# Decoder block: banded self-attention, cross-attention, and a routed mixture-of-experts feed-forward

A Trainium2 kernel in raw Bass, and a series of changes to it. Each change is traced through the code, then its result is given.

The kernel runs three stages over 2 batches of 512 tokens, held in `x_sb` as 8 tiles of 128 rows: self-attention on a band of keys, cross-attention over 8 head pairs, and a feed-forward of 32 routed and 2 shared experts. Each engine has its own program; the tensor engine writes PSUM `banks`, the scalar and vector engines evacuate them, gpsimd splits fp32 operands into high and low parts, and sync issues the loads and stores. In the self-attention stage a batch is a loop of 16 units (4 tiles by 4 key heads): `scores`, `exp_unit`, `mask_unit`, `weigh`, then a division by row sums that come from columns of ones in `va`. Several buffers have two slots chosen by unit or tile parity. Semaphores with running counts order the engines, some of them started above 0 by sync's `sem_inc` so that the first waits pass.

## The inputs

The reference program's inputs, by name, type and shape:

~~~text
x: float32 [2, 512, 256]
ctx_512: float32 [2, 1024, 128]
L0_attn_Wq: float32 [256, 256]
L0_attn_Wkv: float32 [128, 256]
L0_attn_Wproj: float32 [256, 256]
L0_xattn_Wq: float32 [256, 1024]
L0_xattn_Wk: float32 [128, 1024]
L0_xattn_Wv: float32 [128, 1024]
L0_xattn_Wo: float32 [1024, 256]
L0_xattn_bo: float32 [256]
L0_ffn_gate_weight: float32 [32, 256]
L0_ffn_e_score_correction_bias: float32 [32]
L0_ffn_experts_gate_up: float32 [32, 256, 256]
L0_ffn_experts_down: float32 [32, 256, 128]
L0_ffn_shared_gate_w: float32 [256, 256]
L0_ffn_shared_up_w: float32 [256, 256]
L0_ffn_shared_down_w: float32 [256, 256]
~~~

## The kernel

This version passes the check below. Parts that the changes do not touch are left out, as marked.

~~~python
from contextlib import ExitStack
import numpy as np
import concourse.bass as bass
from concourse import mybir
ACT = mybir.ActivationFunctionType
ALU = mybir.AluOpType
AX = mybir.AxisListType
F32 = mybir.dt.float32
F32R = mybir.dt.float32r
BF16 = mybir.dt.bfloat16
P = 128
B, T, C = 2, 512, 256
TILES = T // P
NT = B * TILES
KC = C // P
EPS_LN = 1e-5
EPS_NORM = 1e-6
NH, NKV, HD = 16, 4, 16
REP = NH // NKV
QKH = NH + NKV
QKC = QKH * HD
QKV = QKC + NKV * HD
SCALE_A = HD ** -0.5
GW = REP * HD
XH, XD, M, CD = 16, 64, 1024, 128
SCALE_X = XD ** -0.5
PAIRS = XH // 2
UNITS_X = B * PAIRS
QB = T // P
KB = M // P
QKV_X = (KC + 2) * P
WPAIR = QKV_X + C
CTX_PIECE = B * M // NT
JOBS = 5
NE, NI, GROUPS, TOP_GROUPS, TOP_K, ROUTE_SCALE, SHARED = 32, 128, 8, 4, 6, 2.5, 2
GS = NE // GROUPS
EXPERTS = NE + SHARED
WEXP = KC * 2 * NI + C
PARTS = 3
NONE, TAKEN = -1e30, 1e30
def mk_decoder(nc, ins, out):
    ctx = ExitStack()
    stage_a = ExitStack()
    with ctx:
        def sb(name, shape, dt, stack=ctx):
            return stack.enter_context(nc.sbuf_tensor(name, shape, dt))
        def sem(name):
            return ctx.enter_context(nc.semaphore(name))
        banks = ctx.enter_context(nc.psum_tensor("banks", [P, 8, 512], F32))
# ... lines 50 to 62 left out
        ctx_l = sb("ctx_l", [P, B * M], F32R)
        def sa(name, shape, dt):
            return sb(name, shape, dt, stage_a)
        wqkv = sa("wqkv", [P, KC, QKV], F32)
# ... lines 67 to 81 left out
        qn = sa("qn", [P, QKH, HD], F32)
        ra = sa("ra", [P, QKH, HD], F32)
        rb = sa("rb", [P, QKH, HD], F32)
        hl = sa("hl", [P, 2, QKH, 4, HD], F32R)
        qT = sa("qT", [64, 2, NH, P], F32R)
        kT = sa("kT", [64, TILES, NKV, P], F32R)
        va = sa("va", [P, TILES, NKV, REP, 2 * GW], F32)
        E = sa("E", [P, 2, 2, REP, P], F32)
        y = sa("y", [P, 2, KC, P], F32)
        ri = sa("ri", [GW, P], F32)
        yh = sa("yh", [P, KC, P], F32R)
        yl = sa("yl", [P, KC, P], F32R)
        ctxT = sa("ctxT", [P, B * M], F32)
        stage_a.close()
        stage_b = ExitStack()
        def sx(name, shape, dt):
            return sb(name, shape, dt, stage_b)
        wx_h = sx("wx_h", [P, QKV_X], F32R)
        wx_l = sx("wx_l", [P, QKV_X], F32R)
# ... lines 101 to 128 left out
        def sf(name, shape, dt):
            return sb(name, shape, dt, stage_f)
# ... lines 131 to 165 left out
        YF_BANK, G_BANK, C_BANK, U_BANK = 0, 4, 6, 7
        L_BANKS = (C_BANK, G_BANK + 1)
        S_BANK, PT_BANK, O_BANK, MISC = 0, 4, 6, 7
        Y_BANK, R_BANK = 0, 4
# ... lines 170 to 247 left out
        wa_in = sem("wa_in")
        const_in = sem("const_in")
        ident_ok = sem("ident_ok")
        ones_ok = sem("ones_ok")
        wa_hi = sem("wa_hi")
        wa_ok = sem("wa_ok")
        wp_ok = sem("wp_ok")
        ra_ok = sem("ra_ok")
        v_placed = sem("v_placed")
        var_ok = sem("var_ok")
        sqrt_ok = sem("sqrt_ok")
        rope_b = sem("rope_b")
        dve_step = sem("dve_step")
        xn_ok = sem("xn_ok")
        xT_ps = sem("xT_ps")
        xh_ok = sem("xh_ok")
        xl_ok = sem("xl_ok")
        qkv_ps = sem("qkv_ps")
        qkv_ok = sem("qkv_ok")
# ... lines 267 to 286 left out
        UNITS = TILES * NKV
        def ahead(b, t):
            return b * TILES + t + 2 if t + 2 < TILES else (b + 1) % B * TILES + t + 2 - TILES
        def place(unit, name):
            order = ("k0", "k1", "v0", "v1", "q") if isinstance(unit, int) and unit == 0 else ("q", "k0", "k1", "v0", "v1")
            return unit * JOBS + order.index(name)
        def halves(unit, name):
            order = {"k0": 0, "k1": 2, "q": 4} if isinstance(unit, int) and unit == 0 else {"q": 0, "k0": 4, "k1": 6}
            return unit * 8 + order[name]
        block = ctx.enter_context(nc.Block())
        @block.sync
        def _(sp):
            sp.dma_start(x_sb[:], ins["x"].rearrange("b (t p) c -> p (b t) c", p=P)).then_inc(x_in, 16)
            sp.dma_start(wqkv[:], ins["wqkv"].rearrange("(k p) n -> p k n", p=P)).then_inc(wa_in, 16)
            sp.dma_start(wp[:], ins["wp"].rearrange("(k p) n -> p k n", p=P)).then_inc(wa_in, 16)
            sp.dma_start(cosv[:], ins["cosv"].rearrange("(t p) d -> p t d", p=P)).then_inc(const_in, 16)
            sp.dma_start(sinv[:], ins["sinv"].rearrange("(t p) d -> p t d", p=P)).then_inc(const_in, 16)
            sp.dma_start(mask[:], ins["mask"]).then_inc(const_in, 16)
            sp.sem_inc(o_free, 1)
            sp.sem_inc(o_sum, 2)
            sp.sem_inc(ss_ok, TILES)
            sp.sem_inc(pv_done, 2)
            sp.sem_inc(y_ok, 2)
            sp.sem_inc(nTl2_ok, 4)
            sp.sem_inc(nTl3_ok, 4)
            sp.dma_start(ctxT[:], ins["ctxT"]).then_inc(ctx_in, 16)
            def load_pair(pair):
                sp.dma_start(wraw[:, bass.ds(pair % 2, 1), :].rearrange("p o n -> p (o n)"),
                             ins["wx"][bass.ds(pair, 1)].rearrange("o p n -> p (o n)")).then_inc(wx_in, 16)
            sp.dma_start(wraw[:, 0], ins["wx"][0]).then_inc(wx_in, 16)
            sp.wait_ge(wx_in, 16)
            sp.dma_start(wraw[:, 1], ins["wx"][1]).then_inc(wx_in, 16)
            sp.wait_ge(x1_ok, NT)
            sp.dma_start(bo2[:], ins["bo2"]).then_inc(bo_in, 16)
            with sp.Fori(0, PAIRS - 2) as p:
                sp.wait_ge(wx_used, p + 1)
                sp.wait_ge(wx_in, p * 16 + 32)
                load_pair(p + 2)
            sp.wait_ge(x2_ok, B)
            sp.dma_start(wg[:], ins["wg"].rearrange("(k p) e -> p k e", p=P)).then_inc(gate_in, 16)
            sp.dma_start(ebias[:], ins["ebias"].partition_broadcast(P)).then_inc(gate_in, 16)
            sp.dma_start(sel[:], ins["sel"]).then_inc(gate_in, 16)
            for j in range(2):
                sp.dma_start(wf_raw[:, j], ins["wf"][j]).then_inc(wf_in[j], 16)
            with sp.Fori(1, EXPERTS // 2) as i:
                for j in range(2):
                    sp.wait_ge(wf_ok, i * 2 + j - 1)
                    sp.dma_start(wf_raw[:, j], ins["wf"][bass.ds(i * 2 + j, 1)].rearrange("o p n -> p (o n)"))\
                        .then_inc(wf_in[j], 16)
            o_v = out.rearrange("b (t p) c -> p (b t) c", p=P)
            for r in range(NT // 2):
                sp.wait_ge(y_fin, r + 1)
                sp.dma_start(o_v[:, 2 * r:2 * r + 2], y_out[:, 2 * r:2 * r + 2]).then_inc(out_done, 16)
            sp.wait_ge(out_done, 16 * (NT // 2))
        @block.gpsimd
        def _(pool):
            pool.memset(ident[:], 0.0).then_inc(ident_ok, 1)
            pool.wait_ge(ident_ok, 1)
            pool.affine_select(out=ident[:], in_=ident[:], compare_op=ALU.not_equal, fill=1.0, base=0,
                               pattern=[[-1, P]], channel_multiplier=1).then_inc(ident_ok, 1)
            pool.memset(va[:], 0.0).then_inc(ones_ok, 1)
            pool.wait_ge(ones_ok, 1)
            for r in range(REP):
                pool.memset(va[:, :, :, r, GW + r * HD:GW + (r + 1) * HD], 1.0).then_inc(ones_ok, 1)
            pool.wait_ge(wa_in, 32)
            pool.tensor_copy(wqkv_h[:], wqkv[:]).then_inc(wa_hi, 1)
            pool.wait_ge(wa_hi, 1)
            pool.tensor_tensor(wqkv_l[:], wqkv[:], wqkv_h[:].bitcast(F32), ALU.subtract).then_inc(wa_ok, 1)
            pool.tensor_copy(wp_h[:], wp[:]).then_inc(wa_hi, 1)
            pool.wait_ge(wa_hi, 2)
            pool.tensor_tensor(wp_l[:], wp[:], wp_h[:].bitcast(F32), ALU.subtract).then_inc(wp_ok, 1)
            pool.wait_ge(const_in, 48)
            def rotate(f, t):
                if not (isinstance(f, int) and f == 0):
                    pool.wait_ge(hl_ok, f * 2)
                pool.wait_ge(qn_ok, f + 1)
                pool.sem_inc(pool_go, 1)
                for half in range(2):
                    lo, hi = (0, HD // 2) if half == 0 else (HD // 2, HD)
                    src = slice(HD // 2, HD) if half == 0 else slice(0, HD // 2)
                    pool.tensor_tensor(rb[:, :, lo:hi], qn[:, :, src],
                                       sinv[:, t % TILES, lo:hi].unsqueeze(1).broadcast_to([P, QKH, HD // 2]),
                                       ALU.mult).then_inc(rope_b, 1)
                pool.wait_ge(rope_b, f * 2 + 2)
                pool.wait_ge(ra_ok, f + 1)
                pool.tensor_tensor(rb[:], ra[:], rb[:], ALU.add).then_inc(r_ok, 1)
                pool.wait_ge(r_ok, f + 1)
                pool.wait_ge(hi_ok, f + 1)
                for heads_, los, his in ((slice(0, NH), slice(2, 4), slice(0, 2)), (slice(NH, QKH), slice(1, 4, 2), slice(0, 4, 2))):
                    raw = rb[:, heads_].unsqueeze(2).broadcast_to([P, heads_.stop - heads_.start, 2, HD])
                    pool.tensor_tensor(hl[:, t % 2, heads_, los, :], raw, hl[:, t % 2, heads_, his, :].bitcast(F32),
                                       ALU.subtract).then_inc(hl_ok, 1)
# ... lines 379 to 395 left out
            psteps = [0]
            def split(h_out, l_out, raw, base, ready, waits):
                for s_, v_ in waits:
                    pool.wait_ge(s_, v_)
                pool.sem_inc(pool_go, 1)
                psteps[0] += 1
                pool.tensor_copy(h_out, raw).then_inc(pool_step, 1)
                pool.wait_ge(pool_step, base + psteps[0])
                pool.sem_inc(pool_go, 1)
                pool.tensor_tensor(l_out, raw, h_out.bitcast(F32), ALU.subtract).then_inc(*ready)
            def raw_w(pair, lo, hi):
                slot = bass.ds(pair % 2, 1) if not isinstance(pair, int) else slice(pair % 2, pair % 2 + 1)
                return wraw[:, slot, lo:hi].rearrange("p o n -> p (o n)")
            QK = (KC + 1) * P
            def split_wqk(pair, base, waits):
                split(wx_h[:, 0:QK], wx_l[:, 0:QK], raw_w(pair, 0, QK), base, (wqk_ok, 1), waits)
            def split_wv(pair, base, waits):
                split(wx_h[:, QK:], wx_l[:, QK:], raw_w(pair, QK, QKV_X), base, (wv_ok, 1), waits)
            def split_wo(pair, base):
                slot = bass.ds(pair, 1) if not isinstance(pair, int) else slice(pair, pair + 1)
                wh, wl = (w[:, slot, :].rearrange("p o n -> p (o n)") for w in (wo_h, wo_l))
# ... lines 417 to 419 left out
            def double_q(unit, b):
# ... lines 421 to 426 left out
                pool.wait_ge(q_ok, unit + 1)
            def split_v(unit, b, a, base):
                half = v_hl[:, b, 4 * a:4 * a + 4]
                split(half[:, :, :, 0], half[:, :, :, 1], v_raw[:, a].rearrange("p (k h d) -> p k h d", k=4, h=2), base,
# ... lines 431 to 433 left out
            def add_o(head, h, unit):
# ... lines 435 to 437 left out
                dst = o_all[rows, bass.ds(unit, 1) if not isinstance(unit, int) else slice(unit, unit + 1), :]\
                    .rearrange("p o n -> p (o n)")
                pool.tensor_tensor(dst, dst, o_low[rows], ALU.add).then_inc(o_sum, 1)
                pool.wait_ge(o_sum, head + 3)
            split_wqk(0, 0, [(wx_in, 16)])
# ... lines 443 to 449 left out
            PER_PAIR = 7
# ... lines 451 to 472 left out
                split_v(unit + 1, 1, a, end_base)
            add_o(unit * 2 + 1, 1, unit)
            for h in range(2):
                add_o(unit * 2 + 2 + h, h, unit + 1)
            with pool.Fori(0, PAIRS // 2) as i:
                for j in range(4):
                    pool.wait_ge(onh_ok, i * 4 + j + 1)
                    pool.tensor_tensor(on_l[:, j], on[:, j], on_h[:, j].bitcast(F32), ALU.subtract).then_inc(onl_ok, 1)
            pool.wait_ge(x2_ok, B)
            pool.memset(identb[:], 0.0).then_inc(f_const, 1)
            pool.wait_ge(f_const, 1)
            pool.affine_select(out=identb[:], in_=identb[:], compare_op=ALU.not_equal, fill=1.0, base=0,
                               pattern=[[-1, P]], channel_multiplier=1).then_inc(f_const, 1)
            pool.memset(zrow[:], 0.0).then_inc(f_const, 1)
            pool.wait_ge(gate_in, 48)
            pool.tensor_copy(wg_h[:], wg[:]).then_inc(wg_hi, 1)
            pool.wait_ge(wg_hi, 1)
            pool.tensor_tensor(wg_l[:], wg[:], wg_h[:].bitcast(F32), ALU.subtract).then_inc(wg_ok, 1)
            def split_expert(j, e):
                pool.tensor_copy(wf_h[:, j], wf_raw[:, j]).then_inc(wf_step, 1)
                pool.wait_ge(wf_step, e + 1)
                pool.tensor_tensor(wf_l[:, j], wf_raw[:, j], wf_h[:, j].bitcast(F32), ALU.subtract).then_inc(wf_ok, 1)
# ... lines 495 to 498 left out
                for j in range(2):
                    e = i * 2 + j
                    pool.wait_ge(wf_in[j], i * 16 + 16)
                    pool.wait_ge(d_ps, i * 4 + 2 * j - 2)
                    pool.sem_inc(pool_go, 1)
                    split_expert(j, e)
        @block.scalar
        def _(act):
            def copy_yh(b, t):
                act.wait_ge(y_ok, b * UNITS + (t + 1) * NKV + 2)
                if t:
                    act.wait_ge(proj_ps, b * TILES + t)
                act.activation(yh[:], y[:, t % 2], ACT.Copy).then_inc(yh_ok, 1)
            act.wait_ge(var_ok, 1)
            act.activation(sd[:], ve[:], ACT.Sqrt).then_inc(sqrt_ok, 1)
            with act.Fori(0, B) as b:
                def copy_xh(t):
                    act.wait_ge(xT_ps, b * TILES + t + 1)
                    act.activation(xh[:, :, t * P:(t + 1) * P],
                                   banks[:, t % 2, 0:C].rearrange("p (k n) -> p k n", k=KC),
                                   ACT.Copy).then_inc(xh_ok, 1)
                def copy_qkv(t):
                    act.wait_ge(qkv_ps, b * TILES + t + 1)
# ... lines 522 to 535 left out
            def high_heads(f, t):
                act.wait_ge(r_ok, f + 1)
                act.activation(hl[:, t % 2, 0:NH, 0:2, :], rb[:, 0:NH].unsqueeze(2).broadcast_to([P, NH, 2, HD]), ACT.Copy)
                act.activation(hl[:, t % 2, NH:QKH, 0:4:2, :], rb[:, NH:QKH].unsqueeze(2).broadcast_to([P, NKV, 2, HD]),
                               ACT.Copy).then_inc(hi_ok, 1)
            def place_v(tile, t):
                tile = slice(tile, tile + 1) if isinstance(tile, int) else bass.ds(tile, 1)
                for r in range(REP):
                    last = act.activation(va[:, t % TILES, :, r, r * HD:(r + 1) * HD],
                                          qkv[:, tile, QKC:QKV].rearrange("p o (g d) -> p (o g) d", g=NKV), ACT.Copy)
                last.then_inc(v_placed, 1)
            def even_heads(f, t, k):
                act.wait_ge(qkT_ps, f * 3 + k + 1)
                src = banks[0:64, 2, :].rearrange("p (h n) -> p h n", n=P)
                if k < 2:
                    act.activation(qT[:, t % 2, 8 * k:8 * k + 8:2], src, ACT.Copy).then_inc(even_ok, 1)
                else:
                    act.activation(kT[:, t % TILES, 0:NKV:2], src[:, 0:NKV // 2], ACT.Copy).then_inc(even_ok, 1)
            def exp_unit(unit, n):
                act.wait_ge(s_ps, unit + 1)
                act.wait_ge(pv_done, unit + 1)
                k0 = 0 if n // NKV else 1
                r = 4 + 2 * (n % 2)
                act.activation(E[:, n % 2, k0:2], banks[:, r + k0:r + 2, :].rearrange("p a (h n) -> p a h n", n=P),
                               ACT.Exp, scale=SCALE_A).then_inc(exp_ok, 1)
            act.wait_ge(ones_ok, REP + 1)
            for f in range(2):
                place_v(f, f)
            high_heads(0, 0)
            for k in range(3):
                even_heads(0, 0, k)
            high_heads(1, 1)
            with act.Fori(0, B) as b:
                exp_unit(b * UNITS, 0)
                for n in range(UNITS):
                    t, g = n // NKV, n % NKV
                    if n + 1 < UNITS:
                        exp_unit(b * UNITS + n + 1, n + 1)
                    if g < 3:
                        even_heads(b * TILES + t + 1, t + 1, g)
                    if g == 1:
                        place_v(ahead(b, t), t + 2)
                    if g == 2 and t >= 1:
                        copy_yh(b, t - 1)
                    if g == 3:
                        high_heads(b * TILES + t + 2, t + 2)
                copy_yh(b, TILES - 1)
            def turn_out(i, ps, ok):
                for j in range(4):
                    act.wait_ge(ps, i * 4 + j + 1)
                    act.activation(nT_h[:, :, bass.ds((i * 4 + j) * P, P)],
                                   banks[:, j, 0:C].rearrange("p (k n) -> p k n", k=KC), ACT.Copy).then_inc(ok, 1)
            def high_q(unit, b):
                act.wait_ge(misc_ps, place(unit, "q") + 1)
# ... lines 590 to 599 left out
            def copy_v(unit, a):
                act.wait_ge(misc_ps, place(unit, f"v{a}") + 1)
                if not (isinstance(unit, int) and unit == 0):
                    act.wait_ge(v_ok, unit * 2 - 1 + a)
                act.activation(v_raw[:, a], banks[:, MISC], ACT.Copy).then_inc(misc_out, 1)
            def exp_x(head, h, q):
                act.wait_ge(max_ok, head * QB + q + 1)
                act.activation(probs[:, h, q], banks[:, S_BANK + 2 * (q % 2):S_BANK + 2 * (q % 2) + 2]
                               .rearrange("p a n -> p (a n)"), ACT.Exp, bias=nmax[:, h * QB + q:h * QB + q + 1],
                               accum_out=sums[:, bass.ds(head * QB + q, 1)]).then_inc(ex_ok, 1)
            def high_p(head, kb):
                act.wait_ge(pT_ps, head * KB + kb + 1)
                act.activation(pT_h[:, kb % 4], banks[:, PT_BANK + kb % 2], ACT.Copy).then_inc(pTh_ok, 1)
            def copy_o(head, h, unit):
                act.wait_ge(o_ps, head + 1)
                rows = slice(64 * h, 64 * h + 64)
                act.activation(o_all[rows, bass.ds(unit, 1), :].rearrange("p o n -> p (o n)"), banks[0:64, O_BANK], ACT.Copy)
                act.wait_ge(o_sum, head + 1)
                act.activation(o_low[rows], banks[64:P, O_BANK], ACT.Copy).then_inc(o_free, 1)
            def half(unit, b, h, jobs, scored):
                head = unit * 2 + h
# ... lines 621 to 632 left out
            high_k(0, 0, 0)
            act.wait_ge(var2_ok, 1)
            act.activation(sd[:], ve[:], ACT.Sqrt).then_inc(sqrt2_ok, 1)
            high_k(0, 0, 1)
            copy_v(0, 0)
# ... lines 638 to 651 left out
            def spread_sums(unit, j):
                act.activation(rexp[:, j].rearrange("p q (h d) -> p q h d", h=2),
                               rsum[:, bass.ds(unit, 1)].rearrange("p o h q -> p q (o h)").unsqueeze(3)
                               .broadcast_to([P, QB, 2, XD]), ACT.Copy).then_inc(rexp_ok, 1)
            def high_on(unit, j):
                act.wait_ge(on_ok, unit + 1)
                act.activation(on_h[:, j], on[:, j], ACT.Copy).then_inc(onh_ok, 1)
            for j in range(4):
                spread_sums(j, j)
# ... lines 661 to 664 left out
            for j in range(4):
                high_on(UNITS_X - 4 + j, j)
            act.wait_ge(var3_ok, 1)
            act.activation(sd[:], ve[:], ACT.Sqrt).then_inc(sqrt3_ok, 1)
            with act.Fori(0, NT // 4) as i:
                turn_out(i, nT3_ps, nTh3_ok)
            def silu(n, c):
                act.wait_ge(g_ps, n + 1)
                act.activation(sg[:, c], banks[:, G_BANK + c], ACT.Silu).then_inc(sg_ok, 1)
            def high_h(n, c):
                act.wait_ge(hid_ok, n + 1)
                act.activation(hid_h[:, c], hid[:, c], ACT.Copy).then_inc(hh_ok, 1)
            for c in range(2):
                act.wait_ge(lg_ps, c + 1)
                act.activation(lgT[:, c * 512:(c + 1) * 512], banks[0:NE, L_BANKS[c]], ACT.Copy).then_inc(lgT_ok, 1)
            act.wait_ge(lgN_ps, 1)
            act.activation(sc[:], banks[:, C_BANK, 0:NT * NE].rearrange("p (t e) -> p t e", e=NE), ACT.Sigmoid)\
                .then_inc(sc_ok, 1)
            silu(0, 0)
            for m in range(4):
                silu(m + 1, (m + 1) % 2)
                high_h(m, m % 2)
                if m == 2:
                    act.wait_ge(combT_ps, 1)
                    act.activation(combT[:], banks[0:PARTS * NE, C_BANK].bitcast(BF16), ACT.Copy).then_inc(combT_ok, 1)
            with act.Fori(1, EXPERTS // 2 - 1) as i:
                for m in range(4):
# ... lines 692 to 699 left out
            for r in range(2):
                act.activation(yT[:, r], banks[:, YF_BANK + r], ACT.Copy).then_inc(yT_a, 1)
        @block.vector
        def _(dve):
            def add_x1(dve, b, t):
                dve.wait_ge(proj_ps, b * TILES + t + 1)
                xt = x_sb[:, bass.ds(b * TILES + t, 1), :].rearrange("p o c -> p (o c)")
                dve.tensor_tensor(xt, banks[:, 3, 0:C], xt, ALU.add).then_inc(x1_ok, 1)
            steps = [0]
            def step(ins_, base=0):
                steps[0] += 1
                ins_.then_inc(dve_step, 1)
                dve.wait_ge(dve_step, base + steps[0])
            dve.wait_ge(x_in, 16)
            for t in range(NT):
# ... lines 715 to 727 left out
            with dve.Fori(0, B) as b:
                def norm_x(t):
                    dve.tensor_scalar(xn[:, t % 2], x_sb[:, bass.ds(b * TILES + t, 1), :].rearrange("p o c -> p (o c)"),
                                      mv[:, bass.ds(b * TILES + t, 1), 0], rstd[:, bass.ds(b * TILES + t, 1)],
                                      ALU.subtract, ALU.mult).then_inc(xn_ok, 1)
                def low_x(t):
                    dve.wait_ge(xh_ok, b * TILES + t + 1)
                    dve.tensor_tensor(xl[:, :, t * P:(t + 1) * P],
                                      banks[:, t % 2, 0:C].rearrange("p (k n) -> p k n", k=KC),
                                      xh[:, :, t * P:(t + 1) * P].bitcast(F32), ALU.subtract).then_inc(xl_ok, 1)
                def sum_squares(t):
                    dve.wait_ge(qkv_ok, b * TILES + t + 1)
                    dve.tensor_reduce(ss[:, bass.ds((b * TILES + t) * QKH, QKH)],
                                      sq[:, t].rearrange("p (h d) -> p h d", d=HD), AX.X, ALU.add).then_inc(ss_ok, 1)
# ... lines 742 to 759 left out
            step(dve.reciprocal(s0[:], s1[:]))
            dve.wait_ge(const_in, 48)
            def norm_heads(f, tile):
                if not isinstance(f, int) or f:
                    dve.wait_ge(r_ok, f)
                one = slice(tile, tile + 1) if isinstance(tile, int) else bass.ds(tile, 1)
                dve.tensor_tensor(qn[:], qkv[:, one, 0:QKC].rearrange("p o (h d) -> p (o h) d", d=HD),
                                  s0[:, bass.ds(tile * QKH, QKH)].unsqueeze(2).broadcast_to([P, QKH, HD]),
                                  ALU.mult).then_inc(qn_ok, 1)
            def cosine(f, t):
                dve.wait_ge(qn_ok, f + 1)
                dve.tensor_tensor(ra[:], qn[:], cosv[:, t % TILES].unsqueeze(1).broadcast_to([P, QKH, HD]),
                                  ALU.mult).then_inc(ra_ok, 1)
            def odd_heads(f, t, k):
                dve.wait_ge(qkT_ps, f * 3 + k + 1)
                src = banks[64:P, 2, :].rearrange("p (h n) -> p h n", n=P)
                if k < 2:
                    dve.tensor_copy(qT[:, t % 2, 8 * k + 1:8 * k + 8:2], src).then_inc(odd_ok, 1)
                else:
                    dve.tensor_copy(kT[:, t % TILES, 1:NKV:2], src[:, 0:NKV // 2]).then_inc(odd_ok, 1)
            for f in range(2):
                norm_heads(f, f)
                cosine(f, f)
            for k in range(3):
                odd_heads(0, 0, k)
            first = steps[0]
            PER_BATCH = UNITS
            with dve.Fori(0, B) as b:
                steps[0] = 0
                base = b * PER_BATCH + first
                def mask_unit(n):
                    k0 = 0 if n // NKV else 1
                    dve.wait_ge(exp_ok, b * UNITS + n + 1)
                    dve.tensor_tensor(E[:, n % 2, k0:2], E[:, n % 2, k0:2],
                                      mask[:, k0:2, :].unsqueeze(2).broadcast_to([P, 2 - k0, REP, P]),
                                      ALU.mult).then_inc(mask_ok, 1)
                def norm_y(n):
                    t, g = n // NKV, n % NKV
                    dve.wait_ge(pv_done, b * UNITS + n + 3)
                    dve.wait_ge(y_ok, b * UNITS + n + 2)
                    step(dve.reciprocal(ri[:], banks[GW:2 * GW, n % 2, 0:P]), base)
                    dve.tensor_tensor(y[GW * (g % 2):GW * (g % 2) + GW, t % 2, g // 2], banks[0:GW, n % 2, 0:P], ri[:],
                                      ALU.mult).then_inc(y_ok, 1)
                def low_y(t):
                    dve.wait_ge(yh_ok, b * TILES + t + 1)
                    dve.wait_ge(y_ok, b * UNITS + (t + 1) * NKV + 2)
                    dve.tensor_tensor(yl[:], y[:, t % 2], yh[:].bitcast(F32), ALU.subtract).then_inc(yl_ok, 1)
                def measure(t):
                    dve.wait_ge(x1_ok, b * TILES + t + 1)
                    tt = b * TILES + t
                    dve.bn_stats(stats[:, bass.ds(tt, 1), :].rearrange("p o s -> p (o s)"),
                                 x_sb[:, bass.ds(tt, 1), :].rearrange("p o c -> p (o c)")).then_inc(stats_ok, 1)
                mask_unit(0)
                for n in range(UNITS):
                    t, g = n // NKV, n % NKV
                    if n + 1 < UNITS:
                        mask_unit(n + 1)
                    if g < 3:
                        odd_heads(b * TILES + t + 1, t + 1, g)
                    norm_y(n)
                    if g == 0:
                        norm_heads(b * TILES + t + 2, ahead(b, t))
                    if g == 1:
                        cosine(b * TILES + t + 2, t + 2)
                    if n >= NKV and n % NKV == 1:
                        low_y(n // NKV - 1)
                        if n >= 2 * NKV:
                            measure(n // NKV - 2)
                    if n >= NKV and n % NKV == 3:
                        add_x1(dve, b, n // NKV - 1)
                low_y(TILES - 1)
                add_x1(dve, b, TILES - 1)
                measure(TILES - 2)
                measure(TILES - 1)
                assert steps[0] == PER_BATCH, steps
            def spread(done, var_sem, sqrt_sem, base, measured=False, meanwhile=None):
                for s_, v_ in done:
                    dve.wait_ge(s_, v_)
                if not measured:
                    for t in range(NT):
                        last = dve.bn_stats(stats[:, t, :], x_sb[:, t, :])
                    step(last, base)
                for t in range(NT):
                    last = dve.bn_aggr(mv[:, t, :], stats[:, t, :])
                step(last, base)
                dve.tensor_scalar(ve[:], mv[:, :, 1], EPS_LN, None, ALU.add).then_inc(var_sem, 1)
                if meanwhile:
                    meanwhile()
                dve.wait_ge(sqrt_sem, 1)
                step(dve.reciprocal(sr[:], sd[:]), base)
                step(dve.tensor_tensor(sr[:], sr[:], ve[:], ALU.mult), base)
                step(dve.tensor_tensor(sd[:], sd[:], sr[:], ALU.add), base)
                step(dve.tensor_scalar(sd[:], sd[:], 0.5, None, ALU.mult), base)
                step(dve.reciprocal(rstd[:], sd[:]), base)
            def norm_turn(i, xn_, ok, hi, lo):
                for j in range(4):
                    tt = i * 4 + j
                    dve.tensor_scalar(xn_[:, j], x_sb[:, bass.ds(tt, 1), :].rearrange("p o c -> p (o c)"),
                                      mv[:, bass.ds(tt, 1), 0], rstd[:, bass.ds(tt, 1)],
                                      ALU.subtract, ALU.mult).then_inc(ok, 1)
                for j in range(4):
                    tt = i * 4 + j
                    dve.wait_ge(hi, tt + 1)
                    dve.tensor_tensor(nT_l[:, :, bass.ds(tt * P, P)],
                                      banks[:, j, 0:C].rearrange("p (k n) -> p k n", k=KC),
                                      nT_h[:, :, bass.ds(tt * P, P)].bitcast(F32), ALU.subtract).then_inc(lo, 1)
            def low_q(unit, b):
                for h in range(2):
                    rows = slice(64 * h, 64 * h + 64)
                    dve.wait_ge(mh_ok, halves(unit, "q") + 2 * h + 2)
                    dve.scalar_tensor_tensor(q_ll[rows, b, h], banks[rows, MISC], SCALE_X, q_hh[rows, b, h].bitcast(F32),
                                             ALU.mult, ALU.subtract).then_inc(misc_out if h else half_out, 1)
                dve.wait_ge(misc_out, place(unit, "q") + 1)
                dve.sem_inc(qlo_ok, 1)
            def low_k(unit, b, c):
                cols = slice(c * 512, c * 512 + 512)
                for h in range(2):
                    rows, other = slice(64 * h, 64 * h + 64), slice(64 - 64 * h, P - 64 * h)
                    dve.wait_ge(mh_ok, halves(unit, f"k{c}") + h + 1)
                    last = dve.tensor_tensor(k_st[other, b, h, cols], banks[rows, MISC], k_st[rows, b, h, cols].bitcast(F32),
                                             ALU.subtract)
                last.then_inc(misc_out, 1)
            def max_x(head, h, q):
                dve.wait_ge(sx_ps, head * QB + q + 1)
                dve.tensor_reduce(nmax[:, h * QB + q:h * QB + q + 1],
                                  banks[:, S_BANK + 2 * (q % 2):S_BANK + 2 * (q % 2) + 2]
                                  .rearrange("p a n -> p (a n)"), AX.X, ALU.max, negate=True).then_inc(max_ok, 1)
            def low_p(head, kb):
                dve.wait_ge(pTh_ok, head * KB + kb + 1)
                dve.tensor_tensor(pT_l[:, kb % 4], banks[:, PT_BANK + kb % 2], pT_h[:, kb % 4].bitcast(F32),
                                  ALU.subtract).then_inc(pTl_ok, 1)
# ... lines 891 to 894 left out
                        max_x(head + 1, 1 - h, kb // 2)
                    low_p(head, kb)
                    if jobs and h == 0 and kb in (1, 3, 5):
                        if kb == 1:
                            low_q(unit + 1, 1 - b)
                        else:
                            low_k(unit + 1, 1 - b, kb // 2 - 1)
                if begun:
                    max_x(head + 2, h, 0)
            end_a = first + B * PER_BATCH
            steps[0] = 0
            spread([(stats_ok, NT)], var2_ok, sqrt2_ok, end_a, measured=True, meanwhile=lambda: low_k(0, 0, 0))
            low_k(0, 0, 1)
            with dve.Fori(0, NT // 4) as i:
                norm_turn(i, xn2, xn2_ok, nTh2_ok, nTl2_ok)
            low_q(0, 0)
            for q in range(QB):
                max_x(0, 0, q)
            max_x(1, 1, 0)
            with dve.Fori(0, PAIRS - 1) as p:
                for b in range(B):
# ... lines 916 to 920 left out
            dve.wait_ge(ex_ok, 2 * UNITS_X * QB)
            dve.reciprocal(rsum[:].rearrange("p u h q -> p (u h q)"), sums[:]).then_inc(rs_ok, 1)
            dve.wait_ge(o_sum, 2 * UNITS_X + 2)
            with dve.Fori(0, PAIRS // 2) as i:
                for j in range(4):
                    unit = i * 4 + j
                    dve.wait_ge(rT_ps, unit + 1)
                    dve.tensor_tensor(on[:, j], banks[:, R_BANK + j],
                                      o_all[:, bass.ds(unit, 1), :].rearrange("p o n -> p (o n)"),
                                      ALU.mult).then_inc(on_ok, 1)
            for b in range(B):
                dve.wait_ge(y_used, UNITS_X - 1 + b)
                xt = x_sb[:, b * TILES:(b + 1) * TILES, :].rearrange("p t c -> p (t c)")
                dve.tensor_tensor(xt, banks[:, Y_BANK + 2 * b:Y_BANK + 2 * b + 2].rearrange("p a n -> p (a n)"), xt, ALU.add)\
                    .then_inc(x2_ok, 1)
            spread([(x2_ok, B)], var3_ok, sqrt3_ok, end_a)
            with dve.Fori(0, NT // 4) as i:
                norm_turn(i, xn3, xn3_ok, nTh3_ok, nTl3_ok)
            base_f = end_a
            def weigh_gate(n, c):
                dve.wait_ge(sg_ok, n + 1)
                dve.wait_ge(c_ps, n + 1 - 2 * SHARED)
                dve.tensor_tensor(gc[:, c], banks[:, C_BANK], sg[:, c], ALU.mult).then_inc(gc_ok, 1)
            def hidden(n, c):
                dve.wait_ge(u_ps, n + 1)
                if isinstance(n, int) and n < 2 * SHARED:
                    dve.wait_ge(sg_ok, n + 1)
                    dve.tensor_tensor(hid[:, c], banks[:, U_BANK], sg[:, c], ALU.mult).then_inc(hid_ok, 1)
                else:
                    dve.wait_ge(gc_ok, n + 1 - 2 * SHARED)
                    dve.tensor_tensor(hid[:, c], banks[:, U_BANK], gc[:, c], ALU.mult).then_inc(hid_ok, 1)
                dve.wait_ge(hh_ok, n + 1)
                dve.tensor_tensor(hid_l[:, c], hid[:, c], hid_h[:, c].bitcast(F32), ALU.subtract).then_inc(hlo_ok, 1)
# ... lines 954 to 1007 left out
        def _(pe):
            pe.wait_ge(ident_ok, 2)
            with pe.Fori(0, B) as b:
                def turn_x(t):
# ... lines 1012 to 1042 left out
            def scores(f, t, g):
                if g == 0:
                    pe.wait_ge(even_ok, f * 3 + 3)
                    pe.wait_ge(odd_ok, f * 3 + 3)
                for j, kt in ((0, t - 1), (1, t)):
                    if kt >= 0:
                        mm = pe.matmul(banks[:, 4 + 2 * (g % 2) + j, :], kT[:, kt, g],
                                       qT[:, t % 2, REP * g:REP * (g + 1)], start=True, stop=True)
                mm.then_inc(s_ps, 1)
            def weigh(b, n):
                t, g = n // NKV, n % NKV
                pe.wait_ge(mask_ok, b * UNITS + n + 1)
                pe.wait_ge(y_ok, b * UNITS + n + 1)
                tiles = [(j, kt) for j, kt in ((0, t - 1), (1, t)) if kt >= 0]
                for j, kt in tiles:
                    for r in range(REP):
                        mm = pe.matmul(banks[:, n % 2, 0:P], va[:, kt, g, r], E[:, n % 2, j, r, :],
                                       start=((j, r) == (tiles[0][0], 0)), stop=((j, r) == (1, REP - 1)))
                mm.then_inc(pv_done, 1)
            def project_y(b, t):
                pe.wait_ge(yl_ok, b * TILES + t + 1)
                if t:
                    pe.wait_ge(x1_ok, b * TILES + t)
                three_products(pe, banks[:, 3, 0:C],
                               [(yh[:, k, :], yl[:, k, :], wp_h[:, k, :], wp_l[:, k, :]) for k in range(KC)])\
                    .then_inc(proj_ps, 1)
            for k in range(3):
                turn_heads(0, 0, k)
            pe.wait_ge(v_placed, 2)
            pe.wait_ge(wp_ok, 1)
            scores(0, 0, 0)
            with pe.Fori(0, B) as b:
                for n in range(UNITS):
                    t, g = n // NKV, n % NKV
                    f = b * TILES + t
                    if g < 3:
                        scores(f, t, g + 1)
                        turn_heads(f + 1, t + 1, g)
                    else:
                        scores(f + 1, (t + 1) % TILES, 0)
                    if g == 0:
                        pe.wait_ge(v_placed, f + 1)
                    weigh(b, n)
                    if n >= NKV and g == 2:
                        project_y(b, t - 1)
                project_y(b, TILES - 1)
            pe.wait_ge(x1_ok, NT)
            def turn(i, xn_, xn_sem, ps, lo):
                for j in range(4):
                    pe.wait_ge(xn_sem, i * 4 + j + 1)
                    pe.wait_ge(lo, i * 4 + j + 1)
# ... lines 1094 to 1096 left out
            def begin(job):
                if not (isinstance(job, int) and job == 0):
                    pe.wait_ge(misc_out, job)
            def pair_cols(block):
                return slice(block * P, (block + 1) * P)
# ... lines 1102 to 1156 left out
                def score_next(q):
                    if scored:
                        score(head + 1, unit + h, b if h == 0 else nb, 1 - h, q)
# ... lines 1160 to 1201 left out
            def turn_sums(unit, j):
                pe.wait_ge(rexp_ok, unit + 1)
                for q in range(QB):
                    mm = pe.transpose(banks[:, R_BANK + j, q * P:(q + 1) * P], rexp[:, j, q], ident[:])
                mm.then_inc(rT_ps, 1)
# ... lines 1207 to 1231 left out
            for c in range(2):
# ... lines 1233 to 1239 left out
                mm.then_inc(lg_ps, 1)
            pe.wait_ge(f_const, 3)
            for r in range(4):
                pe.matmul(banks[:, YF_BANK + r], zrow[:, 0:P], zrow[:], start=True, stop=False, skip_group_check=True)
            def turn_logits():
                for t in range(NT):
                    mm = pe.transpose(banks[:, C_BANK, t * NE:(t + 1) * NE], lgT[:, t * P:(t + 1) * P],
                                      ident[0:NE, 0:NE])
                mm.then_inc(lgN_ps, 1)
# ... lines 1249 to 1327 left out
def band_mask():
    key, query = np.arange(P)[:, None], np.arange(P)[None, :]
    return np.stack([key > query, key <= query], axis=1).astype(np.float32)
def pair_weights(wq, wk, wv, wo):
    q = wq.reshape(KC, P, PAIRS, P).transpose(2, 1, 0, 3).reshape(PAIRS, P, KC * P)
    k = wk.reshape(P, PAIRS, P).transpose(1, 0, 2)
    v = wv.reshape(P, PAIRS, P).transpose(1, 0, 2)
    return np.concatenate([q, k, v, wo.reshape(PAIRS, P, C)], axis=2)
# ... lines 1336 to 1341 left out
def selectors():
    one = np.equal(np.arange(PARTS * NE)[:, None] % NE, np.arange(NE)[None, :])
    return np.repeat(one, P, axis=1).astype(np.dtype("bfloat16"))
def kernel(**inputs):
# ... lines 1346 to 1366 left out
    ins = {k: nc.dram_tensor(f"{k}_dram", v.shape, mybir.dt.from_np(v.dtype), kind="ExternalInput").ap()
           for k, v in arrays.items()}
    out = nc.dram_tensor("out_dram", (B, T, C), F32, kind="ExternalOutput").ap()
# ... lines 1370 to 1373 left out
~~~

## The check

Each version is built for the chip and then run in the instruction-level simulator with its race detector on. The run must end, and the outputs must be finite and agree with the reference within bounds. A version can fail by a data race (a PSUM bank conflict among them), a semaphore race, a deadlock, NaN or inf, wrong values, a read of memory that it has not written, or a refusal by the build. The simulator fills memory that was never written with NaN and refuses most reads of bytes that still belong to an earlier tile.

## Change 1, to the kernel above

~~~diff
--- before.py
+++ after.py
@@ -344,6 +344,10 @@
             pool.wait_ge(ident_ok, 1)
             pool.affine_select(out=ident[:], in_=ident[:], compare_op=ALU.not_equal, fill=1.0, base=0,
                                pattern=[[-1, P]], channel_multiplier=1).then_inc(ident_ok, 1)
+            pool.memset(identb[:], 0.0).then_inc(ident_ok, 1)
+            pool.wait_ge(ident_ok, 3)
+            pool.affine_select(out=identb[:], in_=identb[:], compare_op=ALU.not_equal, fill=1.0, base=0,
+                               pattern=[[-1, P]], channel_multiplier=1).then_inc(ident_ok, 1)
             pool.memset(va[:], 0.0).then_inc(ones_ok, 1)
             pool.wait_ge(ones_ok, 1)
             for r in range(REP):
@@ -355,7 +359,7 @@
             pool.tensor_copy(wp_h[:], wp[:]).then_inc(wa_hi, 1)
             pool.wait_ge(wa_hi, 2)
             pool.tensor_tensor(wp_l[:], wp[:], wp_h[:].bitcast(F32), ALU.subtract).then_inc(wp_ok, 1)
-            pool.wait_ge(const_in, 48)
+            pool.wait_ge(const_in, 64)
             def rotate(f, t):
                 if not (isinstance(f, int) and f == 0):
                     pool.wait_ge(hl_ok, f * 2)
@@ -479,10 +483,6 @@
                     pool.wait_ge(onh_ok, i * 4 + j + 1)
                     pool.tensor_tensor(on_l[:, j], on[:, j], on_h[:, j].bitcast(F32), ALU.subtract).then_inc(onl_ok, 1)
             pool.wait_ge(x2_ok, B)
-            pool.memset(identb[:], 0.0).then_inc(f_const, 1)
-            pool.wait_ge(f_const, 1)
-            pool.affine_select(out=identb[:], in_=identb[:], compare_op=ALU.not_equal, fill=1.0, base=0,
-                               pattern=[[-1, P]], channel_multiplier=1).then_inc(f_const, 1)
             pool.memset(zrow[:], 0.0).then_inc(f_const, 1)
             pool.wait_ge(gate_in, 48)
             pool.tensor_copy(wg_h[:], wg[:]).then_inc(wg_hi, 1)
~~~

The building of `identb` moves to the start of the gpsimd program, counted on `ident_ok` instead of `f_const`, and gpsimd's wait on `const_in` goes from 48 to 64. Two things are to be checked: whether the increments of `const_in` and `f_const` still reach every count waited for, and whether the bytes of `identb` belong to no other live buffer from its early write to its last read.

The sync program, printed whole, loads `cosv[:]`, `sinv[:]` and `mask[:]`, each with `.then_inc(const_in, 16)`: 3 x 16 = 48. The vector engine's `dve.wait_ge(const_in, 48)` fits that total. `pool.wait_ge(const_in, 64)` asks for 16 more, so gpsimd stops there. `f_const` falls short as well: two of its three increments are gone, and `pe.wait_ge(f_const, 3)` would see 1. That wait stands in the expert stage, behind `pe.wait_ge(x1_ok, NT)`, so `const_in` is met first.

The early writes to `identb` stand among gpsimd's first instructions, where earlier they stood behind `pool.wait_ge(x2_ok, B)`. The declaration of `identb` is not among the lines printed, so its bytes cannot be placed here; the expert stage that the old position served is not reached, and the counts by themselves stop the run.

`rotate` comes after the blocked wait and holds `.then_inc(r_ok, 1)`, so `r_ok` stays 0. `norm_heads(1, 1)` waits for 1 on the vector engine, and `high_heads(0, 0)` waits for 1 on the scalar engine. `even_heads` follows `high_heads(0, 0)`, so `scores(0, 0, 0)` never sees `even_ok` at 3. No tile reaches `add_x1`, and sync waits on `x1_ok` for 8.

Verdict: it deadlocks.

Result: the version deadlocked.

~~~text
DeadlockException: Deadlock detected!
simulate(): machine quiescent with 25 timeline(s) still parked — deadlock:
  core 0 I-168: parked on SemWait { wait: SyncWait { sync_type: semaphore, id: 180, ant_name: Some("const_in"), wait_mode: sem_ge_imm, wait_value: Some(64), wait_reg: None }, receive_overhead_ns: 8 }
  core 0 I-1992: parked on SemWait { wait: SyncWait { sync_type: semaphore, id: 201, ant_name: Some("r_ok"), wait_mode: sem_ge_imm, wait_value: Some(1), wait_reg: None }, receive_overhead_ns: 7 }
  core 0 I-1994: parked on DeviceAcquire { device: Engine { engine: DVE, component: WAIT_STAGE }, role: OTHER, parts: DeviceParts { mask: 65535, mode: 0 } }
  core 0 I-1996: parked on DeviceAcquire { device: Engine { engine: DVE, component: WAIT_STAGE }, role: OTHER, parts: DeviceParts { mask: 65535, mode: 0 } }
[cut]
~~~

## Change 2, to the kernel above

~~~diff
--- before.py
+++ after.py
@@ -88,7 +88,7 @@
         va = sa("va", [P, TILES, NKV, REP, 2 * GW], F32)
         E = sa("E", [P, 2, 2, REP, P], F32)
         y = sa("y", [P, 2, KC, P], F32)
-        ri = sa("ri", [GW, P], F32)
+        rowsum = sa("rowsum", [P, 2, KC, P], F32)
         yh = sa("yh", [P, KC, P], F32R)
         yl = sa("yl", [P, KC, P], F32R)
         ctxT = sa("ctxT", [P, B * M], F32)
@@ -254,6 +254,8 @@
         wp_ok = sem("wp_ok")
         ra_ok = sem("ra_ok")
         v_placed = sem("v_placed")
+        rec_ok = sem("rec_ok")
+        yn_ok = sem("yn_ok")
         var_ok = sem("var_ok")
         sqrt_ok = sem("sqrt_ok")
         rope_b = sem("rope_b")
@@ -505,7 +507,7 @@
         @block.scalar
         def _(act):
             def copy_yh(b, t):
-                act.wait_ge(y_ok, b * UNITS + (t + 1) * NKV + 2)
+                act.wait_ge(yn_ok, (b * TILES + t + 1) * KC)
                 if t:
                     act.wait_ge(proj_ps, b * TILES + t)
                 act.activation(yh[:], y[:, t % 2], ACT.Copy).then_inc(yh_ok, 1)
@@ -558,6 +560,12 @@
                 r = 4 + 2 * (n % 2)
                 act.activation(E[:, n % 2, k0:2], banks[:, r + k0:r + 2, :].rearrange("p a (h n) -> p a h n", n=P),
                                ACT.Exp, scale=SCALE_A).then_inc(exp_ok, 1)
+            def copy_out(unit, n):
+                t, g = n // NKV, n % NKV
+                act.wait_ge(pv_done, unit + 3)
+                rows = slice(GW * (g % 2), GW * (g % 2) + GW)
+                act.activation(rowsum[rows, t % 2, g // 2], banks[GW:2 * GW, n % 2, 0:P], ACT.Copy)
+                act.activation(y[rows, t % 2, g // 2], banks[0:GW, n % 2, 0:P], ACT.Copy).then_inc(y_ok, 1)
             act.wait_ge(ones_ok, REP + 1)
             for f in range(2):
                 place_v(f, f)
@@ -782,27 +790,22 @@
                 cosine(f, f)
             for k in range(3):
                 odd_heads(0, 0, k)
-            first = steps[0]
-            PER_BATCH = UNITS
             with dve.Fori(0, B) as b:
-                steps[0] = 0
-                base = b * PER_BATCH + first
                 def mask_unit(n):
                     k0 = 0 if n // NKV else 1
                     dve.wait_ge(exp_ok, b * UNITS + n + 1)
                     dve.tensor_tensor(E[:, n % 2, k0:2], E[:, n % 2, k0:2],
                                       mask[:, k0:2, :].unsqueeze(2).broadcast_to([P, 2 - k0, REP, P]),
                                       ALU.mult).then_inc(mask_ok, 1)
-                def norm_y(n):
-                    t, g = n // NKV, n % NKV
-                    dve.wait_ge(pv_done, b * UNITS + n + 3)
-                    dve.wait_ge(y_ok, b * UNITS + n + 2)
-                    step(dve.reciprocal(ri[:], banks[GW:2 * GW, n % 2, 0:P]), base)
-                    dve.tensor_tensor(y[GW * (g % 2):GW * (g % 2) + GW, t % 2, g // 2], banks[0:GW, n % 2, 0:P], ri[:],
-                                      ALU.mult).then_inc(y_ok, 1)
+                def divide(t, k):
+                    count = (b * TILES + t) * KC + k + 1
+                    dve.wait_ge(y_ok, b * UNITS + t * NKV + 2 * k + 4)
+                    dve.reciprocal(rowsum[:, t % 2, k], rowsum[:, t % 2, k]).then_inc(rec_ok, 1)
+                    dve.wait_ge(rec_ok, count)
+                    dve.tensor_tensor(y[:, t % 2, k], y[:, t % 2, k], rowsum[:, t % 2, k], ALU.mult).then_inc(yn_ok, 1)
                 def low_y(t):
                     dve.wait_ge(yh_ok, b * TILES + t + 1)
-                    dve.wait_ge(y_ok, b * UNITS + (t + 1) * NKV + 2)
+                    dve.wait_ge(yn_ok, (b * TILES + t + 1) * KC)
                     dve.tensor_tensor(yl[:], y[:, t % 2], yh[:].bitcast(F32), ALU.subtract).then_inc(yl_ok, 1)
                 def measure(t):
                     dve.wait_ge(x1_ok, b * TILES + t + 1)
@@ -816,7 +819,10 @@
                         mask_unit(n + 1)
                     if g < 3:
                         odd_heads(b * TILES + t + 1, t + 1, g)
-                    norm_y(n)
+                    if g == 0 and t >= 1:
+                        divide(t - 1, 1)
+                    if g == 2:
+                        divide(t, 0)
                     if g == 0:
                         norm_heads(b * TILES + t + 2, ahead(b, t))
                     if g == 1:
@@ -827,11 +833,11 @@
                             measure(n // NKV - 2)
                     if n >= NKV and n % NKV == 3:
                         add_x1(dve, b, n // NKV - 1)
+                divide(TILES - 1, 1)
                 low_y(TILES - 1)
                 add_x1(dve, b, TILES - 1)
                 measure(TILES - 2)
                 measure(TILES - 1)
-                assert steps[0] == PER_BATCH, steps
             def spread(done, var_sem, sqrt_sem, base, measured=False, meanwhile=None):
                 for s_, v_ in done:
                     dve.wait_ge(s_, v_)
@@ -901,9 +907,7 @@
                             low_k(unit + 1, 1 - b, kb // 2 - 1)
                 if begun:
                     max_x(head + 2, h, 0)
-            end_a = first + B * PER_BATCH
-            steps[0] = 0
-            spread([(stats_ok, NT)], var2_ok, sqrt2_ok, end_a, measured=True, meanwhile=lambda: low_k(0, 0, 0))
+            spread([(stats_ok, NT)], var2_ok, sqrt2_ok, 0, measured=True, meanwhile=lambda: low_k(0, 0, 0))
             low_k(0, 0, 1)
             with dve.Fori(0, NT // 4) as i:
                 norm_turn(i, xn2, xn2_ok, nTh2_ok, nTl2_ok)
@@ -933,10 +937,10 @@
                 xt = x_sb[:, b * TILES:(b + 1) * TILES, :].rearrange("p t c -> p (t c)")
                 dve.tensor_tensor(xt, banks[:, Y_BANK + 2 * b:Y_BANK + 2 * b + 2].rearrange("p a n -> p (a n)"), xt, ALU.add)\
                     .then_inc(x2_ok, 1)
-            spread([(x2_ok, B)], var3_ok, sqrt3_ok, end_a)
+            spread([(x2_ok, B)], var3_ok, sqrt3_ok, 0)
             with dve.Fori(0, NT // 4) as i:
                 norm_turn(i, xn3, xn3_ok, nTh3_ok, nTl3_ok)
-            base_f = end_a
+            base_f = 0
             def weigh_gate(n, c):
                 dve.wait_ge(sg_ok, n + 1)
                 dve.wait_ge(c_ps, n + 1 - 2 * SHARED)
~~~

Normalisation of `y` moves from `norm_y` per unit to `divide` per pair of units, with a new `copy_out` defined to move PSUM into `y` and `rowsum`. Two things are to be checked: whether `y_ok` receives an increment per unit for `weigh` and `divide` to wait on, and whether the `dve_step` targets in `spread` equal the increments made once the bases are 0.

`sp.sem_inc(y_ok, 2)` starts `y_ok` at 2. The per-unit increment stood in `norm_y`, which the diff removes; its replacement is the `.then_inc(y_ok, 1)` inside `copy_out`. The diff adds only the definition. The scalar engine's batch loop, printed whole, calls `exp_unit`, `even_heads`, `place_v`, `copy_yh` and `high_heads`. No unit adds to `y_ok`, which stays at 2.

In the batch loop no `step` call remains, and `steps[0]` is no longer reset. The old `first` was the count at loop entry, so base 0 plus the running `steps[0]` in `spread` equals the increments made. That place holds.

`weigh(0, 0)` asks `y_ok` for 1 and `weigh(0, 1)` for 2; both pass. `weigh(0, 2)` asks for 3 and stops the tensor engine. On the vector engine `divide(0, 0)`, at unit 2, asks for 0 + 0 + 0 + 4 = 4 and stops. The scalar engine, at unit 3, enters `exp_unit` for unit 4 and wants `s_ps` at 5; that `scores` call follows `weigh(0, 2)`. No engine can move.

Verdict: it deadlocks.

Result: the version deadlocked.

~~~text
DeadlockException: Deadlock detected!
simulate(): machine quiescent with 24 timeline(s) still parked — deadlock:
  The program has branches, so an instruction said to be still to come may never run.
  Core 0: PE is stuck at I-3453 (Matmult, kernel.py:1063): y_ok (Sem213) is 2 and must be >= 3. Everything found on this core that adds to it has run; SP I-62 (EventSemaphore, just before kernel.py:314) is the last in program order.
  Core 0: DVE is stuck at I-2069 (Reciprocal, kernel.py:803): y_ok (Sem213) is 2 and must be >= 4. Everything found on this core that adds to it has run; SP I-62 (EventSemaphore, just before kernel.py:314) is the last in program order.
  Core 0: PL is stuck at I-211 (TensorTensor
~~~

## Change 3, to the kernel above

~~~diff
--- before.py
+++ after.py
@@ -88,7 +88,7 @@
         va = sa("va", [P, TILES, NKV, REP, 2 * GW], F32)
         E = sa("E", [P, 2, 2, REP, P], F32)
         y = sa("y", [P, 2, KC, P], F32)
-        ri = sa("ri", [GW, P], F32)
+        rowsum = sa("rowsum", [P, 2, KC, P], F32)
         yh = sa("yh", [P, KC, P], F32R)
         yl = sa("yl", [P, KC, P], F32R)
         ctxT = sa("ctxT", [P, B * M], F32)
@@ -254,6 +254,8 @@
         wp_ok = sem("wp_ok")
         ra_ok = sem("ra_ok")
         v_placed = sem("v_placed")
+        rec_ok = sem("rec_ok")
+        yn_ok = sem("yn_ok")
         var_ok = sem("var_ok")
         sqrt_ok = sem("sqrt_ok")
         rope_b = sem("rope_b")
@@ -505,7 +507,7 @@
         @block.scalar
         def _(act):
             def copy_yh(b, t):
-                act.wait_ge(y_ok, b * UNITS + (t + 1) * NKV + 2)
+                act.wait_ge(yn_ok, (b * TILES + t + 1) * KC)
                 if t:
                     act.wait_ge(proj_ps, b * TILES + t)
                 act.activation(yh[:], y[:, t % 2], ACT.Copy).then_inc(yh_ok, 1)
@@ -558,6 +560,12 @@
                 r = 4 + 2 * (n % 2)
                 act.activation(E[:, n % 2, k0:2], banks[:, r + k0:r + 2, :].rearrange("p a (h n) -> p a h n", n=P),
                                ACT.Exp, scale=SCALE_A).then_inc(exp_ok, 1)
+            def copy_out(unit, n):
+                t, g = n // NKV, n % NKV
+                act.wait_ge(pv_done, unit + 3)
+                rows = slice(GW * (g % 2), GW * (g % 2) + GW)
+                act.activation(rowsum[rows, t % 2, g // 2], banks[GW:2 * GW, n % 2, 0:P], ACT.Copy)
+                act.activation(y[rows, t % 2, g // 2], banks[0:GW, n % 2, 0:P], ACT.Copy).then_inc(y_ok, 1)
             act.wait_ge(ones_ok, REP + 1)
             for f in range(2):
                 place_v(f, f)
@@ -573,9 +581,10 @@
                         exp_unit(b * UNITS + n + 1, n + 1)
                     if g < 3:
                         even_heads(b * TILES + t + 1, t + 1, g)
+                    copy_out(b * UNITS + n, n)
                     if g == 1:
                         place_v(ahead(b, t), t + 2)
-                    if g == 2 and t >= 1:
+                    if g == 1 and t >= 1:
                         copy_yh(b, t - 1)
                     if g == 3:
                         high_heads(b * TILES + t + 2, t + 2)
@@ -782,27 +791,22 @@
                 cosine(f, f)
             for k in range(3):
                 odd_heads(0, 0, k)
-            first = steps[0]
-            PER_BATCH = UNITS
             with dve.Fori(0, B) as b:
-                steps[0] = 0
-                base = b * PER_BATCH + first
                 def mask_unit(n):
                     k0 = 0 if n // NKV else 1
                     dve.wait_ge(exp_ok, b * UNITS + n + 1)
                     dve.tensor_tensor(E[:, n % 2, k0:2], E[:, n % 2, k0:2],
                                       mask[:, k0:2, :].unsqueeze(2).broadcast_to([P, 2 - k0, REP, P]),
                                       ALU.mult).then_inc(mask_ok, 1)
-                def norm_y(n):
-                    t, g = n // NKV, n % NKV
-                    dve.wait_ge(pv_done, b * UNITS + n + 3)
-                    dve.wait_ge(y_ok, b * UNITS + n + 2)
-                    step(dve.reciprocal(ri[:], banks[GW:2 * GW, n % 2, 0:P]), base)
-                    dve.tensor_tensor(y[GW * (g % 2):GW * (g % 2) + GW, t % 2, g // 2], banks[0:GW, n % 2, 0:P], ri[:],
-                                      ALU.mult).then_inc(y_ok, 1)
+                def divide(t, k):
+                    count = (b * TILES + t) * KC + k + 1
+                    dve.wait_ge(y_ok, b * UNITS + t * NKV + 2 * k + 4)
+                    dve.reciprocal(rowsum[:, t % 2, k], rowsum[:, t % 2, k]).then_inc(rec_ok, 1)
+                    dve.wait_ge(rec_ok, count)
+                    dve.tensor_tensor(y[:, t % 2, k], y[:, t % 2, k], rowsum[:, t % 2, k], ALU.mult).then_inc(yn_ok, 1)
                 def low_y(t):
                     dve.wait_ge(yh_ok, b * TILES + t + 1)
-                    dve.wait_ge(y_ok, b * UNITS + (t + 1) * NKV + 2)
+                    dve.wait_ge(yn_ok, (b * TILES + t + 1) * KC)
                     dve.tensor_tensor(yl[:], y[:, t % 2], yh[:].bitcast(F32), ALU.subtract).then_inc(yl_ok, 1)
                 def measure(t):
                     dve.wait_ge(x1_ok, b * TILES + t + 1)
@@ -816,7 +820,10 @@
                         mask_unit(n + 1)
                     if g < 3:
                         odd_heads(b * TILES + t + 1, t + 1, g)
-                    norm_y(n)
+                    if g == 0 and t >= 1:
+                        divide(t - 1, 1)
+                    if g == 2:
+                        divide(t, 0)
                     if g == 0:
                         norm_heads(b * TILES + t + 2, ahead(b, t))
                     if g == 1:
@@ -827,11 +834,11 @@
                             measure(n // NKV - 2)
                     if n >= NKV and n % NKV == 3:
                         add_x1(dve, b, n // NKV - 1)
+                divide(TILES - 1, 1)
                 low_y(TILES - 1)
                 add_x1(dve, b, TILES - 1)
                 measure(TILES - 2)
                 measure(TILES - 1)
-                assert steps[0] == PER_BATCH, steps
             def spread(done, var_sem, sqrt_sem, base, measured=False, meanwhile=None):
                 for s_, v_ in done:
                     dve.wait_ge(s_, v_)
@@ -901,9 +908,7 @@
                             low_k(unit + 1, 1 - b, kb // 2 - 1)
                 if begun:
                     max_x(head + 2, h, 0)
-            end_a = first + B * PER_BATCH
-            steps[0] = 0
-            spread([(stats_ok, NT)], var2_ok, sqrt2_ok, end_a, measured=True, meanwhile=lambda: low_k(0, 0, 0))
+            spread([(stats_ok, NT)], var2_ok, sqrt2_ok, 0, measured=True, meanwhile=lambda: low_k(0, 0, 0))
             low_k(0, 0, 1)
             with dve.Fori(0, NT // 4) as i:
                 norm_turn(i, xn2, xn2_ok, nTh2_ok, nTl2_ok)
@@ -933,10 +938,10 @@
                 xt = x_sb[:, b * TILES:(b + 1) * TILES, :].rearrange("p t c -> p (t c)")
                 dve.tensor_tensor(xt, banks[:, Y_BANK + 2 * b:Y_BANK + 2 * b + 2].rearrange("p a n -> p (a n)"), xt, ALU.add)\
                     .then_inc(x2_ok, 1)
-            spread([(x2_ok, B)], var3_ok, sqrt3_ok, end_a)
+            spread([(x2_ok, B)], var3_ok, sqrt3_ok, 0)
             with dve.Fori(0, NT // 4) as i:
                 norm_turn(i, xn3, xn3_ok, nTh3_ok, nTl3_ok)
-            base_f = end_a
+            base_f = 0
             def weigh_gate(n, c):
                 dve.wait_ge(sg_ok, n + 1)
                 dve.wait_ge(c_ps, n + 1 - 2 * SHARED)
~~~

The scalar engine now copies each unit's output and row sums from PSUM with `copy_out`, the vector engine normalises two units at once in `divide`, and `copy_yh` runs one unit earlier. Two things are to be checked: whether the waits on `y_ok`, `yn_ok` and `yh_ok` form no cycle between engines, and whether each `y` and `rowsum` slot is read fully before `copy_out` refills it.

`y_ok` starts at 2 and `copy_out` adds one per unit. `weigh` on unit u wants u + 1, hence `copy_out` of u - 2; `copy_out` of u wants `pv_done` at u + 3, hence `weigh` of u. Its increment is on the second of two activations; the Trainium skill's PSUM page calls ScalarE's queue strict FIFO, and `high_heads` of the passing kernel counts two activations in the same way. `divide(t, 0)`, at unit 4t + 2, needs copies through 4t + 1, and `divide(t - 1, 1)`, at unit 4t, needs them through 4t - 1. `copy_yh(b, t - 1)`, at unit 4t + 1, wants two `yn_ok` per tile, the last from unit 4t; `low_y` follows it. At the end of a batch the order is `copy_out` of unit 15, `divide(TILES - 1, 1)`, `copy_yh`, `low_y`. Each wait points backwards, and a batch gives 8 `yn_ok`.

Slot `t % 2` is refilled from unit 4t + 8. Both divisions of tile t raise `yn_ok` before `copy_yh(b, t)` reads; `yh_ok` then releases `low_y`, `yl_ok` releases `project_y(b, t)`, and that stands before `weigh` of unit 4t + 8, which `copy_out` awaits. Across batches `project_y(b, TILES - 1)` precedes unit 0. Every read is finished.

Verdict: it passes the check.

Result: the version passed the check.
